# A change to a kernel

A Trainium2 kernel in raw Bass. Each change is traced through the code before it is run; then its result is given, and at the end why.

## The inputs

From the reference program:

~~~python
kernel_name = 'mk_flamingo_gated_d2_seqx_r4_1961b1'
~~~

The reference program's inputs, by name, type and shape:

~~~text
x: float32 [2, 1024, 256]
ctx_1024: float32 [2, 64, 256]
fside_Bx8xSxS2_0: float32 [2, 8, 1024, 64]
mask_BxSxS2_ik0: int32 [2, 1024, 64]
g_xattn: float32 [2]
g_ffn: float32 [2]
L0_xattn_gamma: float32 [256]
L0_xattn_beta: float32 [256]
L0_ffn_clip_x: float32 [1]
L0_ffn_clip_down: float32 [1]
L0_ffn_w_gate: float32 [704, 256]
L0_ffn_w_up: float32 [704, 256]
L0_ffn_w_down: float32 [256, 704]
L1_xattn_wq: float32 [256, 256]
L1_xattn_bq: float32 [256]
L1_xattn_wk: float32 [256, 256]
L1_xattn_bk: float32 [256]
L1_xattn_wv: float32 [256, 256]
L1_xattn_bv: float32 [256]
L1_xattn_wo: float32 [256, 256]
L1_xattn_bo: float32 [256]
L1_ffn_gate_w: float32 [256, 8]
L1_ffn_w1: float32 [8, 256, 512]
L1_ffn_b1: float32 [8, 512]
L1_ffn_w2: float32 [8, 512, 256]
L1_ffn_b2: float32 [8, 256]
L1_ffn_ln_g: float32 [8, 256]
L1_ffn_ln_b: float32 [8, 256]
~~~

## The kernel

This version passes the check below. Parts that the changes do not touch are left out, as marked.

~~~python
from contextlib import ExitStack
import concourse.bass as bass
from concourse import mybir
ALU = mybir.AluOpType
ACT = mybir.ActivationFunctionType
AX = mybir.AxisListType
F32 = mybir.dt.float32
BF16 = mybir.dt.bfloat16
I32 = mybir.dt.int32
I16 = mybir.dt.int16
U32 = mybir.dt.uint32
P = 128
LOWEST = -3.4028234663852886e38
FARTHEST = 3.3e38
NONE = 3.4e38
MASKED = -1e30
ROUND = 12582912.0
QMAX = 127.0
RENORM = 1e-5
H0, H1 = 8, 16
TOP = 32
def flamingo_kernel(nc, x, ctx_in, fside, mask, g_xattn, g_ffn, gamma0, beta0, clip_x, clip_down, w_gate, w_up,
                    w_down, wq, bq, wk, bk, wv, bv, wo, bo, gate_w, w1, b1, w2, b2, ln_g, ln_b, out):
    B, S, D = x.shape
    S2 = ctx_in.shape[1]
    I = w_gate.shape[0]
    E, _, F = w1.shape
    NT = B * S // P
    TB = S // P
    DC = D // P
    FC = F // P
    IC = -(-I // P)
    IR = I - (IC - 1) * P
    NG = 4
    GT = NT // NG
    GN = GT * P
    DH0, DH1 = D // H0, D // H1
    KP0, KP1 = H0 // 2, H1 // 2
    HC0, HC1 = H0 // DC, H1 // DC
    VW0, VW1 = DH0 + 1, 2 * DH1
    RW = P // 2
    PAIR_AT = [c * HC1 // 2 + r * 2 + m for r in range(2) for c in range(DC) for m in range(2)]
    UNITS = [(c, n) for n in range(NG) for c in range(IC - 1)]
    for n in range(NG // 2):
        UNITS.insert((n + 1) * (IC - 1) + n, (IC - 1, n))
    UNIT_AT = {cn: k for k, cn in enumerate(UNITS)}
    NU = len(UNITS)
    GU = [UNIT_AT[(c, n)] for n in range(3) for c in range(IC - 1)] + [UNIT_AT[(IC - 1, 0)]]
    GU += [UNIT_AT[(c, 3)] for c in range(IC - 1)] + [UNIT_AT[(IC - 1, 1)]]
    GU_BANKS = ((0, 1), (2, 3), (6, 7))
    XQ_AT = {2: 1, IC - 1: 2, 2 * (IC - 1): 3}
    ROUND_VECTOR = (1, 3, 5)
    DUE = [max(UNIT_AT[(IC - 2, n)], UNIT_AT[(IC - 1, n % 2)]) + 1 for n in range(NG)]
    NX = 2 * B * S // P + E - 1
    NXT, NY = 5, 3
    KEEP_X, KEEP_H, KEEP_E = (7, 8), (12, 20), 29
    CHUNKS = ((0, 4), (4, 8), (8, 12), (12, 14), (14, 16))
    CAP = NT
    TT = 136
    TROWS = 68
    GROUPS = ((0, 3), (3, 6), (6, 9), (9, 11), (11, 12), (12, 13), (13, 15), (15, 16))
    BATCHES = ((0, 1), (1, 2), (2, 4), (4, 8), (8, 16), (16, NX))
    SUM_AT = [t1 + 4 if t1 < 9 else t1 + 3 for _, t1 in GROUPS]
    RANK_AT = [a + 1 for a in SUM_AT]
    GROUP_OF = [next(g for g, (a, b) in enumerate(GROUPS) if a <= t < b) for t in range(NT)]
    BATCH_OF = [next(g for g, (a, b) in enumerate(BATCHES) if a <= k < b) for k in range(NX)]
    EARLY = {NT - 7: -3, NT - 5: -2, NT - 3: -1}
    assert TT >= E * CAP + NX - 2 * NT and TROWS * 2 == TT
    assert (S2, DC, IR, NT, B) == (64, 2, 64, 16, 2)
    with ExitStack() as stack:
        def sb(name, shape, dt=F32):
            return stack.enter_context(nc.sbuf_tensor(name, shape, dt))
        def sem(name):
            return stack.enter_context(nc.semaphore(name))
        PS = [stack.enter_context(nc.psum_tensor(f"bank{i}", [P, 512], F32)) for i in range(8)]
        X = sb("X", [P, NT, D])
        XN = sb("XN", [P, NT, D])
        R = sb("R", [P, 14336])
        WR = sb("WR", [P, 8192])
        EPB = sb("EPB", [P, 4, 1024])
        EB = EPB[:, 0:2]
        PB = EPB[:, 2:4]
        xn_t = sb("xn_t", [P, 2, D])
        xT = sb("xT", [P, 2, DC, P])
        qT = sb("qT", [P, 2, DC, P])
        o_t = sb("o_t", [P, 2, D])
        oT = sb("oT", [P, 2, DC, P])
        tmp = sb("tmp", [P, 2, D])
        ident = sb("ident", [P, P])
        ident_b = sb("ident_b", [P, P], BF16)
# ... lines 91 to 133 left out
        mv = sb("mv", [P, 5, NT, 2])
# ... lines 135 to 161 left out
        table = nc.dram_tensor("slot_table", [TT * P, 3], F32, kind="Internal").ap()
        xn_d = nc.dram_tensor("tokens", [B * S + P, D], F32, kind="Internal").ap()
        y_d = nc.dram_tensor("result", [2 * B * S + TT * P, D], F32, kind="Internal").ap()
# ... lines 165 to 298 left out
        down_scaled = sem("down_scaled")
        x2_added = sem("x2_added")
        x2_ready = sem("x2_ready")
        rs2_ready = sem("rs2_ready")
# ... lines 303 to 353 left out
        def load_y(eng, k, i):
            t0, t1 = CHUNKS[i]
            eng.dma_start(y01[:, k, t0:t1], y_d[k * B * S:(k + 1) * B * S].rearrange(
                "(p t) d -> p t d", p=P)[:, t0:t1]).then_inc(ld_y[k][i], 16)
        @block.sync
        def _(sp):
            def load_aw(t):
                if t >= 4:
                    sp.wait_ge(over_ready, t - 3)
                b, tb = t // TB, t % TB
                sp.dma_start(aw[:, t % 4].rearrange("p (h k) -> p h k", h=H0),
                             fside[b, :, tb * P:(tb + 1) * P, :].rearrange("h p k -> p h k")).then_inc(ld_aw[t % 4], 16)
            def load_x(g):
                sp.dma_start(X[:, g * GT:(g + 1) * GT], x_tiles[:, g * GT:(g + 1) * GT]).then_inc(ld_x[g], 16)
            load_aw(0)
            load_x(0)
# ... lines 370 to 403 left out
            sp.wait_ge(v0_ready, 1)
            sp.dma_start(xn_d[B * S:B * S + P], tmp[:, 0]).then_inc(prefilled, 16)
            for t in range(8, NT):
                load_aw(t)
# ... lines 408 to 434 left out
        def _(pool):
            n_step = [0]
            def link(ins):
                n_step[0] += 1
                ins.then_inc(pool_step, 1)
                pool.wait_ge(pool_step, n_step[0])
            def rstd(which, t0, t1, eps, done):
                pool.wait_ge((stats0, o0_ready, x1_ready, x2_ready, x3_ready)[which], t1)
                r, m = rs[:, which, t0:t1], mv[:, which, t0:t1]
                link(nc.gpsimd.tensor_scalar(r, m[:, :, 1], eps, None, ALU.add))
                link(nc.gpsimd.tensor_tensor(r, r, minus_half[:, 0:t1 - t0], ALU.pow))
                if t1 - t0 == 1:
                    nc.gpsimd.tensor_scalar(nb[:, which, t0:t1], m[:, :, 0], r, -1.0, ALU.mult, ALU.mult).then_inc(done, 1)
                else:
                    link(nc.gpsimd.tensor_tensor(nb[:, which, t0:t1], m[:, :, 0], r, ALU.mult))
                    nc.gpsimd.tensor_scalar(nb[:, which, t0:t1], nb[:, which, t0:t1], -1.0, None, ALU.mult).then_inc(done, 1)
            def select_head(sel, dh, n):
                link(nc.gpsimd.affine_select(out=sel[:], in_=sel[:], compare_op=ALU.is_ge, fill=0.0, base=0,
                                             pattern=[[-dh, n]], channel_multiplier=1))
                link(nc.gpsimd.affine_select(out=sel[:], in_=sel[:], compare_op=ALU.is_ge, fill=0.0, base=dh - 1,
                                             pattern=[[dh, n]], channel_multiplier=-1))
            def keys0(b):
                for c in range(DC):
                    last = nc.gpsimd.tensor_tensor(
                        K0[:, b, c].rearrange("p (h k) -> p h k", h=HC0),
                        ctxT[:, c, b * S2:(b + 1) * S2].unsqueeze(1).to_broadcast([P, HC0, S2]),
                        sel0[:].unsqueeze(2).to_broadcast([P, HC0, S2]), ALU.mult)
                last.then_inc(k0_ready, 1)
# ... lines 463 to 483 left out
            nc.gpsimd.affine_select(out=count_m[:, 0], in_=count_m[:, 0], compare_op=ALU.not_equal, fill=-float(S2),
                                    base=0, pattern=[[-1, P]], channel_multiplier=1).then_inc(consts, 1)
            rstd(0, 0, 1, 1e-5, rs0_ready)
            pool.wait_ge(ctxT_ready, 1)
            keys0(0)
            rstd(0, 1, 2, 1e-5, rs0_ready)
            rstd(0, 2, 3, 1e-5, rs0_ready)
            rstd(0, 3, 4, 1e-5, rs0_ready)
            pool.wait_ge(ld_ctxd, 16 * 4)
            for half in range(2):
                r = slice(half * S2, (half + 1) * S2)
                link(nc.gpsimd.memset(V0[r, :, :, half, DH0:VW0], 1.0))
                link(nc.gpsimd.tensor_copy(V0[r, :, :, half, 0:DH0],
                                           ctx_d[r].rearrange("p b (j a w) -> p b j a w", a=2, w=DH0)[:, :, :, half]))
            nc.gpsimd.memset(tmp[:, 0], 0.0).then_inc(v0_ready, 1)
            def exceed(t):
                u = t % 2
                pool.wait_ge(cut_ready, t + 1)
                if t >= 2:
                    pool.wait_ge(over_tr, t - 1)
                nc.gpsimd.tensor_tensor(over[:, u].rearrange("p (h k) -> p h k", h=H0),
                                        aw[:, t % 4].rearrange("p (h k) -> p h k", h=H0),
                                        cut[:, u].unsqueeze(2).to_broadcast([P, H0, S2]), ALU.subtract).then_inc(over_ready, 1)
            exceed(0)
            for it in range(NT + 2):
                t = it - 1
                if 0 <= t < NT:
                    pool.wait_ge(xn0_ready, t + 1)
                    if t == 0:
                        pool.wait_ge(scaled, 1)
                    nc.gpsimd.tensor_tensor(X[:, t], X[:, t], bet[:], ALU.add).then_inc(xb0_ready, 1)
                t = it - 2
                if 0 <= t < NT - 2:
                    pool.wait_ge(on_ready, t + 1)
                    link(nc.gpsimd.tensor_tensor(o_t[:, t % 2], o_t[:, t % 2], gam[:], ALU.mult))
                    pool.wait_ge(xb0_ready, t + 1)
                    nc.gpsimd.tensor_tensor(X[:, t], X[:, t], o_t[:, t % 2], ALU.add).then_inc(x1_added, 1)
                if it == 1:
                    nc.gpsimd.memset(upper_b[:], 0.0)
# ... lines 523 to 555 left out
                if 5 <= it <= 10:
                    j, half = (it - 5) // 2, (it - 5) % 2
                    src, dst = ((gn, gq), (un, uq), (dn, dq))[j]
                    pool.wait_ge(wround, j + 1)
                    s16 = src.bitcast(I16).rearrange("p c (d two) -> p c d two", two=2)[:, :, :, 0]
                    s16, dst = ((s16[:, half:half + 1], dst[:, half:half + 1]) if j == 2 else
                                (s16[:, :, half * P:(half + 1) * P], dst[:, :, half * P:(half + 1) * P]))
                    nc.gpsimd.tensor_scalar(dst, s16, QMAX, -QMAX - 1.0, ALU.min, ALU.max).then_inc(wquant, 1)
                if 11 <= it <= 14:
                    if it == 11:
                        pool.wait_ge(prefilled, 16 * 3)
                        pool.wait_ge(k1T_ready, 1)
                    b, c = (it - 11) // DC, (it - 11) % DC
                    nc.gpsimd.tensor_tensor(
                        K1[:, b, c].rearrange("p (h k) -> p h k", h=HC1),
                        k1T[:, c, b * S2:(b + 1) * S2].unsqueeze(1).to_broadcast([P, HC1, S2]),
                        sel1[:].unsqueeze(2).to_broadcast([P, HC1, S2]), ALU.mult).then_inc(k1_built, 1)
                if it == 12:
                    pool.wait_ge(wscale, 3)
                    for c in range(DC):
                        last = nc.gpsimd.tensor_scalar(sd_diag[:, c], ident[:], sd[:, c:c + 1], None, ALU.mult)
                    last.then_inc(sd_diag_ready, 1)
                t = it + 4
                if t < NT:
                    rstd(0, t, t + 1, 1e-5, rs0_ready)
                t = it - 2
                if 0 <= t < NT - 3:
                    rstd(2, t, t + 1, 1e-5, rs1_ready)
                if it + 1 < NT - 1:
                    exceed(it + 1)
                t = it - 1
                if 0 <= t < NT:
                    rstd(1, t, t + 1, 1e-5, rso_ready)
                if it == NT - 1:
                    rstd(2, NT - 3, NT - 2, 1e-5, rs1_ready)
            for t in range(NT - 2, NT):
                rstd(2, t, t + 1, 1e-5, rs1_ready)
            for q, k in enumerate(GU):
                if q % 2 == 1:
                    pool.wait_ge(up_ready, q // 2 + 1)
                    nc.gpsimd.tensor_tensor(hid[:, k], silu_odd[q // 2 % 2], up_s[:, q // 2 % 2], ALU.mult).then_inc(hid_pool_ready, 1)
            for t in range(NT):
                pool.wait_ge(down_scaled, t + 1)
                nc.gpsimd.tensor_tensor(X[:, t], tmp[:, t % 2], X[:, t], ALU.add).then_inc(x2_added, 1)
                if t % GT == 1 and t > 1:
                    rstd(3, t - 1 - GT, t - 1, 1e-5, rs2_ready)
            rstd(3, NT - GT, NT, 1e-5, rs2_ready)
            def put(t):
                if t == 0:
                    pool.wait_ge(prefilled, 16 * 3)
                pool.wait_ge(slots_ready, GROUP_OF[t] + 1)
                for k in range(2):
                    nc.gpsimd.indirect_dma_start(
                        out=table[:, :], out_offset=bass.IndirectOffsetOnAxis(ap=slot[:, k, t:t + 1], axis=0),
                        in_=pair[:, k, t], in_offset=None).then_inc(paired, 16)
            for it in range(-4, NT + 7):
                t = it + 4
                if t < NT:
                    pool.wait_ge(xn2_ready, t + 1)
                    nc.gpsimd.tensor_tensor(X[:, t], X[:, t], bo_bc[:], ALU.add).then_inc(x2b_ready, 1)
                for t in range(NT):
                    t0, t1 = GROUPS[GROUP_OF[t]]
                    if it == RANK_AT[GROUP_OF[t]] and t == t0:
                        put(t)
                t = it - 1
                if 0 <= t < NT:
                    rstd(4, t, t + 1, 1e-5, rs3_ready)
                for t in range(NT):
                    t0, t1 = GROUPS[GROUP_OF[t]]
                    if it == RANK_AT[GROUP_OF[t]] + (t - t0) // 3 and t > t0:
                        put(t)
            def token(k):
                return bass.IndirectOffsetOnAxis(ap=tab[:, k].bitcast(U32)[:, 1:2], axis=0)
            def result(k):
                return bass.IndirectOffsetOnAxis(ap=tab[:, k].bitcast(U32)[:, 2:3], axis=0)
            pool.wait_ge(xn_stored, 16 * NT)
            pool.wait_ge(prefilled, 16 * 3)
            for it in range(-NXT, NX + 2):
                k = it - 2
                if 0 <= k:
                    pool.wait_ge(yw_ready, k + 1)
                    nc.gpsimd.indirect_dma_start(out=y_d[:, :], out_offset=result(k), in_=y_t[:, k % NY],
                                                 in_offset=None).then_inc(y_stored[k % NY], 16)
                if 0 <= it < NX:
                    pool.wait_ge(r_ready, it + 1)
                    r = rsx[:, it % 2:it % 2 + 1]
                    link(nc.gpsimd.tensor_scalar(r, mvx[:, it % 2, 1:2], 1e-6, None, ALU.add))
                    nc.gpsimd.tensor_tensor(r, r, minus_half[:, 0:1], ALU.pow).then_inc(rsx_ready, 1)
                k = it + NXT
# ... lines 645 to 653 left out
        def _(pe):
            def matmul(out, lhsT, rhs, start=True, stop=True):
                return nc.tensor.matmul(out, lhsT, rhs, start=start, stop=stop)
            def keep_clock(bank, n):
                for _ in range(n):
                    matmul(PS[bank][:].rearrange("p (c n) -> p c n", n=P), ident_b[:],
                           ones_b[:].unsqueeze(1).to_broadcast([P, 4, P]))
# ... lines 661 to 665 left out
            def x_transpose(t):
                pe.wait_ge(xn0_ready, t + 1)
                if t >= 1:
                    pe.wait_ge(xT_ready, t)
                if t >= 3:
                    pe.wait_ge(signsT_ready, t - 2)
                for c in range(DC):
                    last = nc.tensor.transpose(PS[6][:, c * P:(c + 1) * P], xn_t[:, t % 2, c * P:(c + 1) * P], ident[:])
                last.then_inc(x_tr, 1)
            def over_transpose(t):
                pe.wait_ge(over_ready, t + 1)
                pe.wait_ge(xT_ready, min(t + 3, NT))
                if t >= NT - 2:
                    pe.wait_ge(signsT_ready, t)
                for j in range(KP0):
                    last = nc.tensor.transpose(PS[6][:, j * P:(j + 1) * P], over[:, t % 2, j * P:(j + 1) * P], ident[:])
                last.then_inc(over_tr, 1)
            def count(t):
                if t == 0:
                    pe.wait_ge(consts, 2)
                else:
                    pe.wait_ge(p0_ready, t)
                pe.wait_ge(signsT_ready, t + 1)
                for g in range(2):
                    last = matmul(PS[4][:], count_m[:, g], signsT[:, t % 2, g], start=(g == 0), stop=(g == 1))
                last.then_inc(counted, 1)
            def exp_transpose(t):
                pe.wait_ge(exp0, t + 1)
                if t >= 1:
                    pe.wait_ge(e0T_ready, t)
                for j in range(KP0):
                    last = nc.tensor.transpose(PS[2][:, j * P:(j + 1) * P], e0[:, t % 2, j * P:(j + 1) * P], ident[:])
                last.then_inc(e0_tr, 1)
            def values0(t):
                b = t // TB
                pe.wait_ge(p0_ready, t + 1)
                if t == 0:
                    pe.wait_ge(v0_ready, 1)
                else:
                    pe.wait_ge(o0_ready, t)
                for j in range(KP0):
                    last = matmul(PS[3][:, j * 2 * VW0:(j + 1) * 2 * VW0], p0T[:, t % 2, j * P:(j + 1) * P],
                                  V0[:, b, j].rearrange("p a w -> p (a w)"))
                last.then_inc(pv0, 1)
            def scores_of(t):
                u, b = t % 2, t // TB
                pe.wait_ge(xT_ready, t + 1)
                if t % TB == 0:
                    pe.wait_ge(k0_ready, b + 1)
                if t >= 2:
                    pe.wait_ge(exp0, t - 1)
                for c in range(DC):
                    last = matmul(PS[u][:, c * HC0 * S2:(c + 1) * HC0 * S2], xT[:, u, c], K0[:, b, c])
                last.then_inc(scores0, 1)
# ... lines 720 to 724 left out
            for it in range(NT + 1):
# ... lines 726 to 737 left out
                if 1 <= it <= 4:
                    w = it - 1
                    if w == 0:
                        pe.wait_ge(ld_wattn, 16 * 4)
                    else:
                        pe.wait_ge(wT_ready, w)
                    for dc in range(DC):
# ... lines 745 to 817 left out
            def spread(column, n):
                pe.wait_ge(max_ready, n)
                nc.tensor.transpose(PS[4][:, 0:P], column.to_broadcast([P, P]), ident[:]).then_inc(max_spread, 1)
# ... lines 821 to 828 left out
            for q, k in enumerate(GU):
# ... lines 830 to 834 left out
                if q >= 3:
                    pe.wait_ge(silu_ready, q - 2)
                    pe.wait_ge(hid_ready, (q - 3) // 2 + 1) if q % 2 == 1 else pe.wait_ge(up_ready, (q - 3) // 2 + 1)
                m = P if c < IC - 1 else IR
                for j, w in ((0, gT), (1, uT)):
# ... lines 840 to 848 left out
            def down_product(t):
                n, i = t // GT, t % GT
                half = n // 2
                parts = [(UNIT_AT[(c, n)], c, 0, P) for c in range(IC - 1)]
                parts.append((UNIT_AT[(IC - 1, n % 2)], IC - 1, half * IR, IR))
                pe.wait_ge(hq_ready, DUE[n])
                if t >= 2:
                    pe.wait_ge(down_scaled, t - 1)
                for q, (k, c, p0_, m) in enumerate(parts):
                    last = matmul(PS[6 + t % 2][:, 0:D], hq[p0_:p0_ + m, k, i * P:(i + 1) * P], dT[p0_:p0_ + m, c],
                                  start=(q == 0), stop=(q == IC - 1))
                last.then_inc(down_ps, 1)
            def x2_transpose(t):
                pe.wait_ge(xn2_ready, t + 1)
                if t >= 1:
                    pe.wait_ge(x2T_ready, t)
                if t >= 6:
                    pe.wait_ge(x3T_ready, t - 5)
                for c in range(DC):
                    last = nc.tensor.transpose(PS[4][:, c * P:(c + 1) * P], xn_t[:, t % 2, c * P:(c + 1) * P], ident[:])
                last.then_inc(x2_tr, 1)
            def x3_transpose(t):
                pe.wait_ge(xn3_ready, t + 1)
                pe.wait_ge(x2T_ready, min(t + 5, NT))
                if t >= 1:
                    pe.wait_ge(x3T_ready, t)
                for c in range(DC):
                    last = nc.tensor.transpose(PS[4][:, D + c * P:D + (c + 1) * P], XN[:, t, c * P:(c + 1) * P], ident[:])
                last.then_inc(x3_tr, 1)
            def queries1(t):
                pe.wait_ge(x2T_ready, t + 1)
                if t >= 1:
                    pe.wait_ge(q1_ready, t)
                if t >= 6:
                    pe.wait_ge(gate_ready, t - 5)
                for ec in range(DC):
                    for dc in range(DC):
                        last = matmul(PS[5][:, ec * P:(ec + 1) * P], wT[:, 0, dc, ec * P:(ec + 1) * P], xT[:, t % 2, dc],
                                      start=(dc == 0), stop=(dc == DC - 1))
                last.then_inc(q1_ps, 1)
            def gate_scores(t):
                pe.wait_ge(x3T_ready, t + 1)
                pe.wait_ge(q1_ready, min(t + 5, NT))
                if t >= 1:
                    pe.wait_ge(gate_ready, t)
                for c in range(DC):
                    last = matmul(PS[5][:, D:D + E], x3T[:, t % 2, c], gw[:, c], start=(c == 0), stop=(c == DC - 1))
                last.then_inc(gate_ps, 1)
# ... lines 897 to 910 left out
            def probs_transpose(t):
                pe.wait_ge(exp1, t + 1)
                if t >= 1:
                    pe.wait_ge(p1T_ready, t)
                for j in range(KP1):
                    last = nc.tensor.transpose(PS[2 + j // 4][:, (j % 4) * P:(j % 4 + 1) * P],
                                               EB[:, t % 2, j * P:(j + 1) * P], ident[:])
                last.then_inc(p1_tr, 1)
            def values(t):
# ... lines 920 to 922 left out
                else:
                    pe.wait_ge(down_scaled, NT)
                for c in range(DC):
                    for j in range(c * KP1 // DC, (c + 1) * KP1 // DC):
# ... lines 927 to 932 left out
            def project(t):
                pe.wait_ge(o1_ready, t + 1)
                if t >= 1:
                    pe.wait_ge(x3_ready, t)
                for c in range(DC):
                    last = matmul(PS[7][:, 0:D], oT[:, t % 2, c], wT[:, 3, c], start=(c == 0), stop=(c == DC - 1))
                last.then_inc(proj_ps, 1)
            pe.wait_ge(k1_built, 4)
            pe.wait_ge(v1_ready, 4)
            def prefix(g):
                t0, t1 = GROUPS[g]
                pe.wait_ge(x3_ready, min(SUM_AT[g], NT))
                pe.wait_ge(mb_ready, 2 * g + 1)
                dst = PS[7][:, D:D + (t1 - t0) * E]
                matmul(dst, upper_b[:], mb[:, t0:t1].rearrange("p t e -> p (t e)"), stop=False)
                matmul(dst, ones_b[:], msum[:, t0:t1].rearrange("p t e -> p (t e)"), start=False).then_inc(prefix_ps, 1)
            def stages(it):
                for stage, t in ((attention_scores, it + 1), (probs_transpose, it),
                                 (queries1, it + 2), (gate_scores, it - 3), (project, it - 1), (x2_transpose, it + 3),
                                 (x3_transpose, it - 2), (values, it)):
                    if 0 <= t < NT:
                        stage(t)
                for g, (t0, t1) in enumerate(GROUPS):
                    if it == SUM_AT[g]:
                        prefix(g)
# ... lines 958 to 969 left out
            def token_transpose(k):
                pe.wait_ge(ld_xt[k % NXT], 16 * (k // NXT + 1))
                if k >= 2:
                    pe.wait_ge(xeT_ready, k - 1)
                for c in range(DC):
                    last = nc.tensor.transpose(PS[7 * (k % 2)][:, c * P:(c + 1) * P], xt[:, k % NXT, c * P:(c + 1) * P],
                                               ident[:])
                last.then_inc(xe_tr, 1)
            def up(k):
                pe.wait_ge(w1c_ready, k + 1)
                pe.wait_ge(xeT_ready, k + 1)
                if k >= 2:
                    pe.wait_ge(gelu_ready, k - 1)
                for c in range(FC):
                    for dc in range(DC):
                        last = matmul(PS[1 + k % 2][:, c * P:(c + 1) * P], w1c[:, k % 2, dc, c * P:(c + 1) * P],
                                      xT[:, k % 2, dc], start=(dc == 0), stop=(dc == DC - 1))
                last.then_inc(h_ps, 1)
            def down_expert(k):
                e = pe.value_load(tile_e[0:1, k:k + 1], min_val=0, max_val=E - 1)
                pe.wait_ge(gelu_ready, k + 1)
                if k >= 2:
                    pe.wait_ge(r_ready, k - 1)
                for c in range(FC):
                    last = matmul(PS[5 + k % 2][:, 0:D], hT[:, k % 2, c * P:(c + 1) * P], w2s[:, bass.ds(e, 1), c],
                                  start=(c == 0), stop=(c == FC - 1))
                last.then_inc(o_ps, 1)
# ... lines 997 to 1001 left out
        def _(act):
            n_step = [0]
            def link(ins):
                n_step[0] += 1
                ins.then_inc(act_step, 1)
                act.wait_ge(act_step, n_step[0])
            def normalise(dst, src, which, t):
                return nc.scalar.activation(dst, src, ACT.Identity, scale=rs[:, which, t:t + 1], bias=nb[:, which, t:t + 1])
            def fetch(function, i):
                nc.scalar.activation(warm[:, i:i + 1], minus_half[:, 0:1], function)
            def norm0(t):
                if t >= 2:
                    act.wait_ge(x_tr, t - 1)
                normalise(xn_t[:, t % 2], X[:, t], 0, t).then_inc(xn0_ready, 1)
            def negate(t):
                act.wait_ge(halved, t + 1)
                top = halves[:, t % 2, 1]
                nc.scalar.activation(top, top, ACT.Copy, scale=-1.0).then_inc(negated, 1)
# ... lines 1020 to 1024 left out
            def evac_x(t):
                act.wait_ge(x_tr, t + 1)
                if t >= 2:
                    act.wait_ge(scores0, t - 1)
                nc.scalar.activation(xT[:, t % 2].rearrange("p c n -> p (c n)"), PS[6][:, 0:D],
                                     ACT.Copy).then_inc(xT_ready, 1)
            def exponentials0(t):
                u = t % 2
                act.wait_ge(nmax0, t + 1)
                if t >= 2:
                    act.wait_ge(e0_tr, t - 1)
                if t >= 4:
                    act.wait_ge(o0_ready, t - 3)
                for h in range(H0):
                    last = nc.scalar.activation(e0[:, u, h * S2:(h + 1) * S2], PS[u][:, h * S2:(h + 1) * S2], ACT.Exp,
                                                bias=nmax[:, u, h:h + 1], accum_out=ssum[:, t % 4, h:h + 1])
                last.then_inc(exp0, 1)
            def evac_exp(t):
                act.wait_ge(e0_tr, t + 1)
                if t >= 2:
                    act.wait_ge(p0_ready, t - 1)
                nc.scalar.activation(e0T[:, t % 2], PS[2][:], ACT.Copy).then_inc(e0T_ready, 1)
# ... lines 1047 to 1134 left out
            def round_x(g):
                nc.scalar.activation(XN[:, g * GT:(g + 1) * GT], XN[:, g * GT:(g + 1) * GT], ACT.Identity, scale=isx,
                                     bias=rnd).then_inc(xr_ready, 1)
            def evac_xq(g):
                act.wait_ge(xq_tr, g + 1)
                nc.scalar.activation(xqT[:, :, g * GN:(g + 1) * GN],
                                     PS[4 + g % 2][:].bitcast(BF16).rearrange("p (c n) -> p c n", c=DC),
                                     ACT.Copy).then_inc(xqT_ready, 1)
# ... lines 1143 to 1165 left out
            def exponentials(t):
                u = t % 2
                act.wait_ge(nmax1, t + 1)
                for h in range(HC1):
                    last = nc.scalar.activation(EB[:, u, h * S2:(h + 1) * S2], PS[0][:, h * S2:(h + 1) * S2], ACT.Exp,
                                                bias=nmax[:, u, h:h + 1])
                last.then_inc(half_exp1, 1)
                act.wait_ge(diff1, t + 1)
                nc.scalar.activation(EB[:, u, 512:1024], EB[:, u, 512:1024], ACT.Exp).then_inc(exp1, 1)
            for it in range(-4, NT + 5):
# ... lines 1176 to 1188 left out
                if 0 <= t < NT:
                    act.wait_ge(rs2_ready, t // GT + 1)
                    if t >= 2:
                        act.wait_ge(x2_tr, t - 1)
# ... lines 1193 to 1266 left out
        def _(dve):
            n_step = [0]
            V = nc.vector
            def link(ins):
                n_step[0] += 1
                ins.then_inc(dve_step, 1)
                dve.wait_ge(dve_step, n_step[0])
            def stats(src, dst, done):
                link(V.bn_stats(st6[:, 0], src))
                V.bn_aggr(dst, st6[:, 0]).then_inc(done, 1)
            def mark(ins):
                n_step[0] += 1
                ins.then_inc(dve_step, 1)
                return n_step[0]
            def wait_step(n):
                dve.wait_ge(dve_step, n)
            at = {}
            def norm0_stats(t):
                dve.wait_ge(ld_x[t // GT], 16)
                at["norm0", t] = mark(V.bn_stats(st6[:, t % 4], X[:, t]))
            def norm0_moments(t):
                wait_step(at["norm0", t])
                V.bn_aggr(mv[:, 0, t], st6[:, t % 4]).then_inc(stats0, 1)
            def halve(t):
                dve.wait_ge(ld_aw[t % 4], 16 * (t // 4 + 1))
                w = aw[:, t % 4].rearrange("p (h a k) -> p h a k", h=H0, a=2)
                V.tensor_tensor(halves[:, t % 2, 1], w[:, :, 0], w[:, :, 1], ALU.max)
                V.tensor_tensor(halves[:, t % 2, 0], w[:, :, 0], w[:, :, 1], ALU.min).then_inc(halved, 1)
            def best(t, a, r):
                if r == 1:
                    wait_step(at["dropped", a])
                elif a == 0:
                    dve.wait_ge(halved, t + 1)
                else:
                    dve.wait_ge(negated, t + 1)
                for h in range(H0):
                    last = V.max(tops[:, a, h, 8 * r:8 * r + 8], halves[:, t % 2, a, h])
                at["best", a] = mark(last)
            def drop(t, a):
                wait_step(at["best", a])
                for h in range(H0):
                    last = V.match_replace(halves[:, t % 2, a, h], tops[:, a, h, 0:8], halves[:, t % 2, a, h], LOWEST)
                at["dropped", a] = mark(last)
            def cut_pairs(t):
                wait_step(at["best", 0])
                wait_step(at["best", 1])
                at["either"] = mark(V.scalar_tensor_tensor(either, tops[:, 1], -1.0, tops[:, 0], ALU.mult, ALU.max))
            def cut_least(t):
                wait_step(at["either"])
                if t >= 2:
                    dve.wait_ge(over_ready, t - 1)
                V.tensor_reduce(cut[:, t % 2], either, AX.X, ALU.min).then_inc(cut_ready, 1)
            def exceed_last(t):
                u = t % 2
                dve.wait_ge(cut_ready, t + 1)
                dve.wait_ge(over_ready, t)
                dve.wait_ge(over_tr, t - 1)
                V.tensor_tensor(over[:, u].rearrange("p (h k) -> p h k", h=H0),
                                aw[:, t % 4].rearrange("p (h k) -> p h k", h=H0),
                                cut[:, u].unsqueeze(2).to_broadcast([P, H0, S2]), ALU.subtract).then_inc(over_ready, 1)
            def keep(t):
                u = t % 2
                dve.wait_ge(counted, t + 1)
                dve.wait_ge(e0T_ready, t + 1)
                if t >= 2:
                    dve.wait_ge(pv0, t - 1)
                V.scalar_tensor_tensor(p0T[:, u], PS[4][:], limit[:, 0:1], e0T[:, u], ALU.is_lt, ALU.mult).then_inc(p0_ready, 1)
            def score_max(t):
                dve.wait_ge(scores0, t + 1)
                V.tensor_reduce(nmax[:, t % 2, 0:H0], PS[t % 2][:].rearrange("p (h k) -> p h k", h=H0), AX.X, ALU.max,
                                negate=True).then_inc(nmax0, 1)
            def values_of(t):
                return PS[3][:, 0:H0 * VW0].rearrange("p (h w) -> p h w", h=H0)
            def kept_sum(t):
                dve.wait_ge(pv0, t + 1)
                u = t % 2
                at["den"] = mark(V.scalar_tensor_tensor(den[:, u, 0:H0], ssum[:, t % 4], RENORM, values_of(t)[:, :, DH0],
                                                        ALU.mult, ALU.add))
            def kept_inverse(t):
                u = t % 2
                wait_step(at["den"])
                at["rden"] = mark(V.reciprocal(rden[:, u, 0:H0], den[:, u, 0:H0]))
            def output(t):
                u = t % 2
                wait_step(at["rden"])
                if t >= 2:
                    dve.wait_ge(x1_added, t - 1)
                at["o"] = mark(V.tensor_tensor(o_t[:, u].rearrange("p (h w) -> p h w", h=H0), values_of(t)[:, :, 0:DH0],
                                               rden[:, u, 0:H0].unsqueeze(2).to_broadcast([P, H0, DH0]), ALU.mult))
            def output_stats(t):
                wait_step(at["o"])
                at["o_st"] = mark(V.bn_stats(st6[:, 4], o_t[:, t % 2]))
            def output_moments(t):
                wait_step(at["o_st"])
                V.bn_aggr(mv[:, 1, t], st6[:, 4]).then_inc(o0_ready, 1)
            def x1_stats(t):
                dve.wait_ge(x1_added, t + 1)
                at["x1"] = mark(V.bn_stats(st6[:, 5], X[:, t]))
            def x1_moments(t):
                wait_step(at["x1"])
                V.bn_aggr(mv[:, 2, t], st6[:, 5]).then_inc(x1_ready, 1)
            def x1_absmax(t0, t1):
                dve.wait_ge(xn1_ready, t1)
                return V.tensor_reduce(amax[:, t0:t1], XN[:, t0:t1], AX.X, ALU.max, apply_absolute_value=True)
            WEIGHTS = ((gn, sgu[:, 0], isgu[:, 0]), (un, sgu[:, 1], isgu[:, 1]), (dn[:, :, 0:I], sd[:], isd[:]))
            def weight_max(j):
                dve.wait_ge(ld_wffn, 16 * 9)
                at["wmax"] = mark(V.tensor_reduce(WEIGHTS[j][1], WEIGHTS[j][0], AX.X, ALU.max, apply_absolute_value=True))
            def weight_scale(j):
                wait_step(at["wmax"])
                at["ws"] = mark(V.tensor_scalar(WEIGHTS[j][1], WEIGHTS[j][1], 1.0 / QMAX, None, ALU.mult))
            def weight_inverse(j):
                wait_step(at["ws"])
                V.reciprocal(WEIGHTS[j][2], WEIGHTS[j][1]).then_inc(wscale, 1)
            def add_late_output(t):
                dve.wait_ge(on_ready, t + 1)
                link(V.tensor_tensor(o_t[:, t % 2], o_t[:, t % 2], gam[:], ALU.mult))
                dve.wait_ge(xb0_ready, t + 1)
                V.tensor_tensor(X[:, t], X[:, t], o_t[:, t % 2], ALU.add).then_inc(x1_added, 1)
            def mask_bias():
                dve.wait_ge(ld_mask, 16)
                V.tensor_scalar(mask_b[:], mask_i[:], 0.0, MASKED, ALU.is_equal, ALU.mult).then_inc(mask_ready, 1)
            def mask_factor(step):
                dve.wait_ge(mask_ready, 1) if step == 0 else wait_step(at["mask"])
                at["mask"] = mark(
                    V.tensor_reduce(vfac[:, 0], mask_b[:], AX.X, ALU.max) if step == 0 else
                    V.tensor_scalar(vfac[:, 0], vfac[:, 0], -1.0, None, ALU.is_ge) if step == 1 else
                    V.reciprocal(vfac[:, 1], vfac[:, 0]) if step == 2 else
                    V.scalar_tensor_tensor(vfac[:, 2], vfac[:, 0], tgx[1], vfac[:, 1], ALU.mult, ALU.mult))
            def clip_sigmoid(step):
                if step == 0:
                    dve.wait_ge(clips_ready, 1)
                    at["sig"] = mark(V.tensor_scalar(esum, eclip, 1.0, None, ALU.add))
                else:
                    wait_step(at["sig"])
                    at["sig"] = mark(V.reciprocal(sig, esum))
            halve(0)
            best(0, 0, 0)
# ... lines 1405 to 1416 left out
            for it in range(NT - 1):
# ... lines 1418 to 1458 left out
                if it == 6:
                    dve.wait_ge(kv1_ps, 2)
                    for half in range(2):
                        r = slice(half * S2, (half + 1) * S2)
                        for b in range(B):
                            V.tensor_tensor(V1[r, b, :, half * DH1:(half + 1) * DH1],
                                            PS[7][r, b * D:(b + 1) * D].rearrange("p (j a w) -> p j a w", a=2, w=DH1)[:, :, half],
                                            bv_bc[r].rearrange("p (j a w) -> p j a w", a=2, w=DH1)[:, :, half],
                                            ALU.add).then_inc(v1_ready, 1)
            exceed_last(NT - 1)
            keep(NT - 2)
# ... lines 1470 to 1504 left out
            def clip_x(g):
                if g == 0:
                    dve.wait_ge(sx_ready, 1)
                    link(V.tensor_scalar(XN[:, 0:GT], XN[:, 0:GT], isx, ROUND, ALU.mult, ALU.add))
                else:
                    dve.wait_ge(xr_ready, g)
                s16 = XN[:, g * GT:(g + 1) * GT].bitcast(I16).rearrange("p t (d two) -> p t d two", two=2)[:, :, :, 0]
                V.tensor_scalar(xq[:, g * GT:(g + 1) * GT], s16, QMAX, -QMAX - 1.0, ALU.min, ALU.max).then_inc(xq_ready, 1)
            clip_x(0)
            clip_x(1)
            def hidden_max(q):
                dve.wait_ge(hid_ready, q // 2 + 1) if q % 2 == 0 else dve.wait_ge(hid_pool_ready, q // 2 + 1)
                return V.tensor_reduce(hmax[:, q:q + 1], hid[:, GU[q]], AX.X, ALU.max, apply_absolute_value=True)
            for q in range(0, NU, 2):
                k = GU[q]
                c = UNITS[k][0]
                dve.wait_ge(silu_ready, q + 1)
                V.scalar_tensor_tensor(hid[:, k], PS[GU_BANKS[q % 3][1]][:], sxgu[:, 1, c:c + 1], silu,
                                       ALU.mult, ALU.mult).then_inc(hid_ready, 1)
                if q in (0, 2):
                    clip_x(2 + q // 2)
                if q >= 2:
                    hidden_max(q - 2)
                if q >= 4:
                    hidden_max(q - 3)
            for q in (NU - 3, NU - 2, NU - 1):
                last = hidden_max(q)
            link(last)
            V.tensor_reduce(hm, hmax[:], AX.X, ALU.max).then_inc(max_ready, 1)
            dve.wait_ge(max_spread, 2)
            link(V.tensor_reduce(hmall, PS[4][:, 0:P], AX.X, ALU.max))
            link(V.tensor_scalar(sh, hmall, sig[:, 1:2], 1.0 / QMAX, ALU.mult, ALU.mult))
            link(V.reciprocal(ish, sh))
            V.tensor_scalar(shg, sh, tgf[0], None, ALU.mult).then_inc(sh_ready, 1)
            dve.wait_ge(sh_ready, 1)
            link(V.tensor_scalar(sd_bc[:], sd_bc[:], shg, None, ALU.mult))
            def clip_hidden(k):
                if k in ROUND_VECTOR:
                    wait_step(at["rounded", k])
                else:
                    dve.wait_ge(hr_ready, k + 1 - sum(r < k for r in ROUND_VECTOR))
                s16 = hid[:, k].bitcast(I16).rearrange("p (d two) -> p d two", two=2)[:, :, 0]
                V.tensor_scalar(hq[:, k], s16, QMAX, -QMAX - 1.0, ALU.min, ALU.max).then_inc(hq_ready, 1)
            def down_scale(t):
                dve.wait_ge(down_ps, t + 1)
                if t >= 2:
                    dve.wait_ge(x2_added, t - 1)
                V.tensor_tensor(tmp[:, t % 2], PS[6 + t % 2][:, 0:D], sd_bc[:], ALU.mult).then_inc(down_scaled, 1)
            def x2_stats(t):
                dve.wait_ge(x2_added, t + 1)
                at["x2", t] = mark(V.bn_stats(st6[:, t % 6], X[:, t]))
            def x2_moments(t):
                wait_step(at["x2", t])
                V.bn_aggr(mv[:, 3, t], st6[:, t % 6]).then_inc(x2_ready, 1)
            def masked_scores(t):
                u = t % 2
                dve.wait_ge(scores1, t + 1)
                if t >= 2:
                    dve.wait_ge(p1_tr, t - 1)
                S3 = [PS[r][:].rearrange("p (h k) -> p h k", h=HC1) for r in range(2)]
                V.tensor_reduce(nmax[:, u, 0:HC1], S3[0], AX.X, ALU.max, negate=True).then_inc(nmax1, 1)
                link(V.tensor_reduce(nmax[:, u, HC1:2 * HC1], S3[1], AX.X, ALU.max, negate=True))
                V.tensor_tensor(EB[:, u, 512:1024].rearrange("p (h k) -> p h k", h=HC1), S3[1],
                                nmax[:, u, HC1:2 * HC1].unsqueeze(2).to_broadcast([P, HC1, S2]),
                                ALU.add).then_inc(diff1, 1)
            dve.wait_ge(prefilled, 16 * 3)
            for k in ROUND_VECTOR:
                at["rounded", k] = mark(V.tensor_scalar(hid[:, k], hid[:, k], ish, ROUND, ALU.mult, ALU.add))
            clipped = 0
            for t in range(NT + 3):
                if t < NT:
                    n, i = t // GT, t % GT
                    more = DUE[n + 1] - DUE[n] if n + 1 < NG else 0
                    due = DUE[n] + min(more, -(-more * (i + 1) // (GT - 1)))
                    while clipped < due:
                        clip_hidden(clipped)
                        clipped += 1
                    down_scale(t)
                if t == NT:
                    masked_scores(0)
                if 0 <= t - 2 < NT:
                    x2_stats(t - 2)
                if 0 <= t - 3 < NT:
                    x2_moments(t - 3)
            s0, best8, first8, both8, s1, s2 = (gs[:, i] for i in range(6))
            diff, e21, den2 = (rt[:, i] for i in range(3))
            V.memset(gs[:, 2:4], NONE)
            link(V.memset(msum[:, 0], 0.0))
            def choose(g):
                t0, t1 = GROUPS[g]
                t = slice(t0, t1)
                dve.wait_ge(gate_ready, t1)
                link(V.tensor_scalar(s0[:, t], s0[:, t], -FARTHEST, FARTHEST, ALU.max, ALU.min))
                for i in range(t0, t1):
                    last = V.max(best8[:, i], s0[:, i])
                link(last)
            def mark_best(g):
                t0, t1 = GROUPS[g]
                t = slice(t0, t1)
                V.tensor_copy(first8[:, t, 0:1], best8[:, t, 0:1])
                V.tensor_tensor(diff[:, t], best8[:, t, 1], best8[:, t, 0], ALU.subtract).then_inc(dexp_in, 1)
                link(V.tensor_copy(both8[:, t, 0:2], best8[:, t, 0:2]))
                for i in range(t0, t1):
                    V.match_replace(s1[:, i], first8[:, i], s0[:, i], LOWEST)
                    last = V.match_replace(s2[:, i], both8[:, i], s0[:, i], LOWEST)
                link(last)
            def sum_choices(g):
                t0, t1 = GROUPS[g]
                t = slice(t0, t1)
                V.tensor_scalar(hot[:, 0, t], s1[:, t], LOWEST, None, ALU.is_equal)
                last = V.tensor_scalar(mb[:, t], s2[:, t], LOWEST, None, ALU.is_equal)
                if t1 - t0 == 1:
                    last.then_inc(mb_ready, 1)
                    dve.wait_ge(mb_ready, 2 * g + 1)
                else:
                    link(last)
                V.tensor_tensor(hot[:, 1, t], mb[:, t], hot[:, 0, t], ALU.subtract)
                for i in range(t0, t1):
                    last = V.tensor_tensor(msum[:, i + 1], msum[:, i], mb[:, i], ALU.add)
                    link(last) if i < t1 - 2 else last.then_inc(mb_ready, 1)
                    if i >= t1 - 2:
                        dve.wait_ge(mb_ready, 2 * g + 1 + i - (t1 - 2))
            def ranks(g):
                t0, t1 = GROUPS[g]
                dve.wait_ge(prefix_ps, g + 1)
                if g == 0:
                    dve.wait_ge(consts, 3)
                link(V.tensor_tensor(val[:, t0:t1], PS[7][:, D:D + (t1 - t0) * E].rearrange("p (t e) -> p t e", e=E),
                                     base8[:].unsqueeze(1).to_broadcast([P, t1 - t0, E]), ALU.add))
            def slots(g):
                t0, t1 = GROUPS[g]
                t = slice(t0, t1)
                dve.wait_ge(dexp_out, g + 1)
                if g == 0:
                    dve.wait_ge(pads_ready, 8)
                for k in range(2):
                    V.tensor_tensor(hot_val[:, k, t], hot[:, k, t], val[:, t], ALU.mult)
                link(V.tensor_scalar(den2[:, t], e21[:, t], 1.0, None, ALU.add))
                V.tensor_reduce(slot_f[:, :, t], hot_val[:, :, t], AX.X, ALU.add)
                link(V.reciprocal(den2[:, t], den2[:, t]))
            def weights(g):
                t0, t1 = GROUPS[g]
                t = slice(t0, t1)
                V.tensor_copy(slot[:, :, t], slot_f[:, :, t])
                link(V.tensor_scalar(pair[:, 0, t, 0], den2[:, t], tgf[1], None, ALU.mult))
                V.tensor_tensor(pair[:, 1, t, 0], pair[:, 0, t, 0], e21[:, t], ALU.mult).then_inc(slots_ready, 1)
            for it in range(-1, NT + 6):
# ... lines 1652 to 1676 left out
                if 0 <= t < NT:
                    dve.wait_ge(proj_ps, t + 1)
                    dve.wait_ge(x2b_ready, t + 1)
                    link(V.scalar_tensor_tensor(X[:, t], PS[7][:, 0:D], vfac[:, 2, t:t + 1], X[:, t], ALU.mult, ALU.add))
                    stats(X[:, t], mv[:, 4, t], x3_ready)
                for g, (t0, t1) in enumerate(GROUPS):
                    if it == t1 + 3 < SUM_AT[g]:
                        mark_best(g)
            dve.wait_ge(prefix_ps, len(GROUPS) + 1)
            link(V.tensor_scalar(ex[:, 0], PS[0][:, 0:E], float(P - 1), None, ALU.add))
            link(V.tensor_copy(exi[:], ex[:, 0]))
            link(V.tensor_scalar(exi[:], exi[:], 7, None, ALU.logical_shift_right))
            link(V.tensor_copy(ex[:, 1], exi[:]))
            V.tensor_scalar(ex[:, 7], ex[:, 1], -1.0, float(CAP), ALU.mult, ALU.add)
            link(V.tensor_copy(ex[:, 2], ex[:, 1]))
            i, n = 2, 1
            while n < E:
                V.tensor_copy(ex[:, i + 1, 0:n], ex[:, i, 0:n])
                link(V.tensor_tensor(ex[:, i + 1, n:E], ex[:, i, n:E], ex[:, i, 0:E - n], ALU.add))
                i, n = i + 1, 2 * n
            cmp = tile_cmp[:, :, 0:E - 1]
            link(V.tensor_tensor(cmp, tile_no[:].unsqueeze(2).to_broadcast([P, NX, E - 1]),
                                 ex[:, i, 0:E - 1].unsqueeze(1).to_broadcast([P, NX, E - 1]), ALU.is_ge))
            link(V.tensor_reduce(tile_ef[:], cmp, AX.X, ALU.add))
            link(V.tensor_tensor(cmp, cmp, ex[:, 7, 0:E - 1].unsqueeze(1).to_broadcast([P, NX, E - 1]), ALU.mult))
            V.tensor_copy(tile_e[:], tile_ef[:])
            link(V.tensor_reduce(tile_rf[:], cmp, AX.X, ALU.add))
            link(V.tensor_tensor(tile_rf[:], tile_rf[:], tile_no[:], ALU.add))
            V.tensor_copy(tile_r[:], tile_rf[:]).then_inc(tiles_ready, 1)
            dve.wait_ge(tiles_ready, 1)
            dve.wait_ge(ld_w2, 16 * 5)
            def flat(ap):
                return ap.rearrange("p a d -> p (a d)")
            def add_bias(k):
                expert[k] = dve.value_load(tile_e[0:1, k:k + 1], min_val=0, max_val=E - 1)
                dve.wait_ge(ld_xt[k % NXT], 16 * (k // NXT + 1))
                V.tensor_tensor(o_t[:, k % 2], xt[:, k % NXT], flat(b2s[:, bass.ds(expert[k], 1)]), ALU.add).then_inc(xb_ready, 1)
            expert = {}
            for it in range(-1, NX + 1):
                j, v = it - 1, (it - 1) % 2
                if 0 <= j:
# ... lines 1718 to 1720 left out
                    e = expert.pop(j)
                    link(V.scalar_tensor_tensor(y_t[:, j % NY], tmp[:, v], mvx[:, v, 0:1],
                                                flat(lgs[:, bass.ds(e, 1)]), ALU.subtract, ALU.mult))
                    V.scalar_tensor_tensor(y_t[:, j % NY], y_t[:, j % NY], rsx[:, v:v + 1], flat(lbs[:, bass.ds(e, 1)]),
                                           ALU.mult, ALU.add).then_inc(y_ready, 1)
                k, u = it, it % 2
                if 0 <= k < NX:
                    dve.wait_ge(o_ps, k + 1)
                    dve.wait_ge(xb_ready, k + 1)
                    at["r"] = mark(V.tensor_tensor(tmp[:, u], PS[5 + u][:, 0:D], o_t[:, u], ALU.add))
                if 0 <= it + 1 < NX:
                    add_bias(it + 1)
                if 0 <= k < NX:
                    wait_step(at["r"])
                    link(V.bn_stats(st6[:, u], tmp[:, u]))
                    V.bn_aggr(mvx[:, u], st6[:, u]).then_inc(r_ready, 1)
            for i, (t0, t1) in enumerate(CHUNKS):
                dve.wait_ge(ld_y[0][i], 16)
                link(V.tensor_tensor(X[:, t0:t1], X[:, t0:t1], y01[:, 0, t0:t1], ALU.add))
                dve.wait_ge(ld_y[1][i], 16)
                V.tensor_tensor(X[:, t0:t1], X[:, t0:t1], y01[:, 1, t0:t1], ALU.add).then_inc(summed, 1)
_INS = ['x', 'ctx_1024', 'fside_Bx8xSxS2_0', 'mask_BxSxS2_ik0', 'g_xattn', 'g_ffn', 'L0_xattn_gamma', 'L0_xattn_beta',
        'L0_ffn_clip_x', 'L0_ffn_clip_down', 'L0_ffn_w_gate', 'L0_ffn_w_up', 'L0_ffn_w_down', 'L1_xattn_wq',
        'L1_xattn_bq', 'L1_xattn_wk', 'L1_xattn_bk', 'L1_xattn_wv', 'L1_xattn_bv', 'L1_xattn_wo', 'L1_xattn_bo',
        'L1_ffn_gate_w', 'L1_ffn_w1', 'L1_ffn_b1', 'L1_ffn_w2', 'L1_ffn_b2', 'L1_ffn_ln_g', 'L1_ffn_ln_b']
_OUTS = [((2, 1024, 256), 'float32')]
def kernel(**inputs):
# ... lines 1748 to 1753 left out
    for name in _INS:
        a = _np.ascontiguousarray(inputs[name])
        arrays[f"in_{name}_dram"] = a
        args.append(nc.dram_tensor(f"in_{name}_dram", a.shape, _mybir.dt.from_np(a.dtype), kind="ExternalInput").ap())
    for i, (shape, dtype) in enumerate(_OUTS):
        dt = _mybir.dt.from_np(_np.dtype(dtype))
        args.append(nc.dram_tensor(f"out_{i}_dram", shape, dt, kind="ExternalOutput").ap())
# ... lines 1761 to 1765 left out
~~~

## The check

Each version is built for the chip and then run in the instruction-level simulator with its race detector on. The run must end, and the outputs must be finite and agree with the reference within bounds. A version can fail by a data race, a semaphore race, a deadlock, NaN or inf, wrong values, a read of memory that it has not written, or a refusal by the build. The simulator fills memory that was never written with NaN and refuses most reads of bytes that still belong to an earlier tile.

## Change 1, to the kernel above

~~~diff
--- before.py
+++ after.py
@@ -48,6 +48,7 @@
     GU = [UNIT_AT[(c, n)] for n in range(3) for c in range(IC - 1)] + [UNIT_AT[(IC - 1, 0)]]
     GU += [UNIT_AT[(c, 3)] for c in range(IC - 1)] + [UNIT_AT[(IC - 1, 1)]]
     GU_BANKS = ((0, 1), (2, 3), (6, 7))
+    POOL_ADDS = 2 * GT
     XQ_AT = {2: 1, IC - 1: 2, 2 * (IC - 1): 3}
     ROUND_VECTOR = (1, 3, 5)
     DUE = [max(UNIT_AT[(IC - 2, n)], UNIT_AT[(IC - 1, n % 2)]) + 1 for n in range(NG)]
@@ -594,12 +595,13 @@
                 if q % 2 == 1:
                     pool.wait_ge(up_ready, q // 2 + 1)
                     nc.gpsimd.tensor_tensor(hid[:, k], silu_odd[q // 2 % 2], up_s[:, q // 2 % 2], ALU.mult).then_inc(hid_pool_ready, 1)
-            for t in range(NT):
+            for t in range(POOL_ADDS):
                 pool.wait_ge(down_scaled, t + 1)
                 nc.gpsimd.tensor_tensor(X[:, t], tmp[:, t % 2], X[:, t], ALU.add).then_inc(x2_added, 1)
                 if t % GT == 1 and t > 1:
                     rstd(3, t - 1 - GT, t - 1, 1e-5, rs2_ready)
-            rstd(3, NT - GT, NT, 1e-5, rs2_ready)
+            for t in range(POOL_ADDS - GT, NT, GT):
+                rstd(3, t, t + GT, 1e-5, rs2_ready)
             def put(t):
                 if t == 0:
                     pool.wait_ge(prefilled, 16 * 3)
@@ -1548,10 +1550,16 @@
             def down_scale(t):
                 dve.wait_ge(down_ps, t + 1)
                 if t >= 2:
-                    dve.wait_ge(x2_added, t - 1)
+                    dve.wait_ge(x2_added, min(t - 1, POOL_ADDS))
                 V.tensor_tensor(tmp[:, t % 2], PS[6 + t % 2][:, 0:D], sd_bc[:], ALU.mult).then_inc(down_scaled, 1)
+            def add_down(t):
+                dve.wait_ge(down_scaled, t + 1)
+                at["added", t] = mark(V.tensor_tensor(X[:, t], tmp[:, t % 2], X[:, t], ALU.add))
             def x2_stats(t):
-                dve.wait_ge(x2_added, t + 1)
+                if t < POOL_ADDS:
+                    dve.wait_ge(x2_added, t + 1)
+                else:
+                    wait_step(at["added", t])
                 at["x2", t] = mark(V.bn_stats(st6[:, t % 6], X[:, t]))
             def x2_moments(t):
                 wait_step(at["x2", t])
@@ -1582,10 +1590,16 @@
                     down_scale(t)
                 if t == NT:
                     masked_scores(0)
-                if 0 <= t - 2 < NT:
+                if 0 <= t - 2 < POOL_ADDS:
                     x2_stats(t - 2)
-                if 0 <= t - 3 < NT:
+                if POOL_ADDS <= t - 1 < NT:
+                    x2_stats(t - 1)
+                if POOL_ADDS <= t < NT:
+                    add_down(t)
+                if 0 <= t - 3 < POOL_ADDS:
                     x2_moments(t - 3)
+                if POOL_ADDS <= t - 1 < NT:
+                    x2_moments(t - 1)
             s0, best8, first8, both8, s1, s2 = (gs[:, i] for i in range(6))
             diff, e21, den2 = (rt[:, i] for i in range(3))
             V.memset(gs[:, 2:4], NONE)
~~~

### Trace

1. The diff, hunk by hunk, with NT=16, NG=4, GT=4.
 - Constant: `POOL_ADDS = 2 * GT` = 8.
 - Pool: the residual add `X[:, t] += tmp[:, t % 2]` with `x2_added` now runs for t=0..7. The final `rstd(3, NT - GT, NT, ...)` becomes a loop over t=4, 8, 12 calling `rstd(3, t, t + GT, ...)`. It touches `rs`, `nb`, `mv[:, 3]`, `x2_ready`, `rs2_ready`.
 - Vector helpers: `down_scale` waits `x2_added` at `min(t - 1, 8)`; the new `add_down` updates `X` from `tmp`; `x2_stats` waits either on `x2_added` or on the `dve_step` mark.
 - Vector loop: tiles 0..7 keep lags of 2 (stats) and 3 (moments); tiles 8..15 get a lag of 1 for both, with `add_down(t)` in between.

2. Semaphore totals. `x2_added` now tops out at 8. Printed waiters: `down_scale` asks for at most 8 and `x2_stats` for t<8 asks for at most 8. No printed wait asks for more. `rs2_ready` gets one increment at Pool trip t=5 (tiles 0..3) and three after the loop (4..7, 8..11, 12..15), so four in all. The printed ACT wait is `rs2_ready, t // GT + 1`, at most 4. The count agrees.

3. Does `tmp` get overwritten early? `down_scale(8)` waits `x2_added` 7, so Pool has finished tile 6, which used `tmp[:, 0]`. `down_scale(9)` waits 8, so tile 7 on `tmp[:, 1]` is done. `down_scale(10)` rewrites `tmp[:, 0]`, last read by `add_down(8)`. At trip 9, `x2_stats(8)` ran `wait_step(at["added", 8])`, so that read completed earlier. `down_scale(11)` follows `x2_stats(9)` of trip 10 in the same way. This closes.

4. Does `add_down` read finished `tmp` data? It issues `dve.wait_ge(down_scaled, t + 1)`, and every `down_scaled` increment comes from Vector's own `down_scale`. The Trainium skill's VectorE page says that a same-engine read after write needs a semaphore, and this wait provides it. At trip 8 the value is 9, with nine increments already issued, so no hang. Operands are three SBUF tensors of [P, D] F32 over all 128 partitions, legal for Vector.

5. The scratch `st6[:, t % 6]`. At trip 9: `x2_stats(7)` writes slot 1, `x2_stats(8)` slot 2, then `x2_moments(6)` reads slot 0 and `x2_moments(8)` reads slot 2. At trip 10: `x2_stats(9)` writes slot 3, `x2_moments(7)` reads slot 1, `x2_moments(9)` reads slot 3. No slot is reused while awaiting its moments. Each moments call waits on its mark, `at["x2", t]`. Scratch is sound.

6. The order of `x2_ready` increments. The increment sits on `V.bn_aggr(mv[:, 3, t], st6[:, t % 6]).then_inc(x2_ready, 1)`. The two conditions are `0 <= t - 3 < POOL_ADDS` and `POOL_ADDS <= t - 1 < NT`. Run by hand:
 - trips 3..8: moments 0..5, `x2_ready` = 6.
 - trip 9: moments(6) gives 7, then moments(8) gives 8.
 - trip 10: moments(7) gives 9, then moments(9) gives 10.
 - trip 11: t-3=8 is outside the first condition; moments(10) gives 11.
 - trip 16: moments(15) gives 16.
 So the eighth increment belongs to tile 8, and tile 7's moments are the ninth.

7. Who relies on a count of 8 meaning tiles 0..7? After Pool's add of tile 7, the loop's first call is `rstd(3, 4, 8, 1e-5, rs2_ready)`. Its guard is `pool.wait_ge((stats0, o0_ready, x1_ready, x2_ready, x3_ready)[which], t1)` with t1=8. Then it reads `m = mv[:, which, t0:t1]`, that is `mv[:, 3, 4:8]`, including tile 7. The wait is met once moments(8) completes in trip 9, whereas `mv[:, 3, 7]` is written only in trip 10.

8. Could another edge order the two accesses? Pool after its last add has waited only `down_scaled` 8 and `x2_ready` 8; neither follows moments(7). In the other direction, between moments(8) and moments(7) Vector runs `down_scale(10)` (waits `down_ps` 11 and `x2_added` 8), `x2_stats(9)`, `add_down(10)` and any `clip_hidden` calls. None waits for `rs2_ready` or anything Pool does after `x2_added` 8. PE's `down_product(10)` waits `hq_ready` and `down_scaled` 9, again nothing from this `rstd`. So the Pool read of `mv[:, 3, 7]` and the Vector write of it are unordered on every schedule.

9. The practical effect. After `x2_ready` 8, Pool is probably already parked at that wait, since its last add precedes `x2_stats(7)`. It reads at once, while Vector still has at least three larger instructions before moments(7). Tile 7's variance and mean are then bytes that no printed line has written for row 3 of `mv`; that could carry NaN into `rs`, `nb` and the normalised tile. The lines 135 to 161 are left out, so whether anything presets them is not visible. This is the same missing order seen as a value.

10. Is the semaphore itself racy? All `x2_ready` increments come from Vector in its queue order, a strict FIFO per the Trainium skill's PSUM page. The wait for 8 is always met by the same instruction, so the count is deterministic and only its meaning is wrong.

11. The other groups. `rstd(3, 0, 4)` at Pool trip 5 waits 4, met by moments(0..3). `rstd(3, 8, 12)` waits 12: the first twelve increments are moments 0..6, 8, 7, 9, 10, 11, which cover 8..11. `rstd(3, 12, 16)` waits 16, all tiles. Only the middle group is hurt.

12. Hang check. Pool's adds 0..7 need `down_scaled` up to 8, given at trips 0..7. `masked_scores(0)` at trip 16 needs `scores1`; `attention_scores` is left out, but tile 0's normalisation needs only the first `rs2_ready`. No cycle appears in the printed lines.

13. Weighing. The unordered read of `mv[:, 3, 7]` by Pool against Vector's write in trip 10 holds on every schedule. The NaN symptom depends on timing and on unwritten contents, so it ranks second. The forecast is a failure reported as a data race on `mv`.

Verdict before the run: it fails with a data race (chance of passing: 4 in 100).

### Result

The version read memory that it had not written, or went out of bounds.

~~~text
RuntimeError: Attempt to read data for sbuf tensor mv (id: 60) accessed memory that's partially uninitialized
~~~

## Trying a fix

Steps 6 to 9 found it: the message's partially uninitialized `mv` fits the read of `mv[:, 3, 4:8]` by `rstd(3, 4, 8, ...)`, released by tile 8's `x2_ready` increment. Tile 7's moments must come before tile 8's, which trip 9 allows.

~~~diff
--- before.py
+++ after.py
@@ -1597,6 +1597,8 @@
                 if POOL_ADDS <= t < NT:
                     add_down(t)
-                if 0 <= t - 3 < POOL_ADDS:
+                if 0 <= t - 3 < POOL_ADDS - 1:
                     x2_moments(t - 3)
+                if t - 1 == POOL_ADDS:
+                    x2_moments(POOL_ADDS - 1)
                 if POOL_ADDS <= t - 1 < NT:
                     x2_moments(t - 1)
~~~

Trip 9 now runs moments 6, 7 and 8, so the eighth increment belongs to tile 7 and later counts follow tile order. `x2_stats(7)` already stands earlier in that trip, slot 1 of `st6` stays intact until then, and the total stays 16. No cross-engine wait is added. The main risk left is a wait for `x2_added` above 8 in lines left out, which would deadlock. Chance of passing: 88 in 100.

The patched version passed the check.

The run confirms that tile order in `x2_ready` lets the version pass; the patched version was not run on a chip. The patch cures the fault: the eighth increment again vouches for tile 7. It gives up only one trip of lag for tile 7's moments, which now follow `x2_stats(7)` in trip 9. The add on Vector and the lag of 1 for tiles 8 to 15 stay. The feared wait for `x2_added` above 8 did not show, and the printed lines show no other place to mend.

## Why change 1 failed

The deciding rule comes from the code: a count of n stands for tiles 0 to n-1 only if the first n increments belong to exactly those tiles. Before the change one branch at a lag of 3 issued all 16 moments in tile order. The refusal of unwritten memory comes from the check. On a chip (not run) Pool would take whatever bytes lie there unless Vector got there first, and would spoil tile 7's `rs` and `nb`: real harm.

The trace in hindsight. The error is in step 13, which put "a data race on `mv`" first and the unwritten read second. Steps 6 to 8 hold.

Step 9 already held the deciding facts: Pool "is probably already parked at that wait", and several Vector instructions separate `x2_moments(8)` from `x2_moments(7)`. With that order the read comes before the conflicting write has been made, and the bytes have no printed earlier writer. `x2_moments` is the printed writer of row 3, once per tile.

The check says that a read of memory the version has not written is itself a failure, so the read meets that refusal at once. Step 9 treated the effect as a possible NaN carried onward, without applying that refusal. The counts in steps 2, 5, 6 and 11 hold on recount. The patched version changes only where tile 7's moments stand.

To carry over. When a change gives some tiles a shorter lag before a shared counting semaphore, list the increments by tile and check that each waited count still covers the tiles read. If the missing write is the first to the bytes read and the reader is already waiting, expect an unwritten read before a race report.
